# A change to a kernel

A Trainium2 kernel in raw Bass. Each change is traced through the code before it is run; then its result is given, and at the end why.

## The inputs

From the reference program:

~~~python
kernel_name = 'mk_decoder_postln_d1_seqx_r2_6d5044'
~~~

The reference program's inputs, by name, type and shape:

~~~text
x: float32 [8, 512, 512]
ctx_1024: float32 [8, 512, 512]
mask_BxS2_bk0: bool [8, 512]
L0_attn_qkv_w: float32 [512, 1536]
L0_attn_qkv_b: float32 [1536]
L0_attn_out_w: float32 [512, 512]
L0_attn_out_b: float32 [512]
L0_attn_norm1_w: float32 [512]
L0_attn_norm2_w: float32 [512]
L0_attn_mlp_w1: float32 [512, 2048]
L0_attn_mlp_b1: float32 [2048]
L0_attn_mlp_w2: float32 [2048, 512]
L0_attn_mlp_b2: float32 [512]
L0_xattn_ln_x_g: float32 [512]
L0_xattn_ln_x_b: float32 [512]
L0_xattn_ln_l_g: float32 [512]
L0_xattn_ln_l_b: float32 [512]
L0_xattn_q_gamma: float32 [64]
L0_xattn_k_gamma: float32 [64]
L0_xattn_W_q: float32 [512, 512]
L0_xattn_W_kv: float32 [512, 1024]
L0_xattn_W_out: float32 [512, 512]
L0_xattn_b_out: float32 [512]
L0_ffn_w_int8: int32 [512, 512]
L0_ffn_weight_scale: float32 []
L0_ffn_bias: float32 [512]
~~~

## The kernel

This version passes the check below. Parts that the changes do not touch are left out, as marked.

~~~python
from contextlib import ExitStack
import concourse.bass as bass
from concourse import mybir
F32 = mybir.dt.float32
F32R = mybir.dt.float32r
BF16 = mybir.dt.bfloat16
I32 = mybir.dt.int32
ACT = mybir.ActivationFunctionType
ALU = mybir.AluOpType
AX = mybir.AxisListType.X
P = 128
B, L, E = 8, 512, 512
TT = L // P
FT = E // P
H1, D1 = 16, 32
CH = P // D1
NC = H1 // CH
FF = 4 * E
GT = FF // P
H2, D2 = 8, 64
KV = 2 * L
KT = KV // P
SC = L + (L - P) + (L - 2 * P) + (L - 3 * P)
ROUND = 1.5 * 2 ** 23
def plan_banks(fills, before):
    per_turn = fills_of([bank for _, bank in fills])
    at, seen = {}, [0] * 8
    for name, bank in fills:
        at[name] = (bank, seen[bank])
        seen[bank] += 1
    def bank_of(name):
        return at[name][0]
    def count(name, i):
        bank, n = at[name]
        return before[bank] + i * per_turn[bank] + n + 1
    def count_first(bank, i):
        return before[bank] + i * per_turn[bank] + 1
    after = [before[k] + B * per_turn[k] for k in range(8)]
    return bank_of, count, count_first, after
def fills_of(banks):
    banks = list(banks)
    return [banks.count(k) for k in range(8)]
def plus(a, b):
    return [p + q for p, q in zip(a, b)]
def rows(dram, i):
    return dram[bass.ds(i * L, L), :].rearrange("(t p) e -> p t e", p=P)
def per_partition(vec):
    return vec.rearrange("(f p) -> p f", p=P)
def on_all_partitions(vec):
    return vec.rearrange("(a e) -> a e", a=1).to_broadcast([P, vec.shape[0]])
def layer_norm(sb, sem, tag, tiles, eps=1e-5):
# ... lines 52 to 54 left out
    rstd = sb(f"{tag}_rstd", [P, tiles])
    minus_half = sb(f"{tag}_minus_half", [P, tiles])
    stats_ready = sem(f"{tag}_stats_ready")
    aggr_ready = sem(f"{tag}_mean_var_ready")
    var_ready = sem(f"{tag}_var_eps_ready")
    rstd_ready = sem(f"{tag}_rstd_ready")
    preset = sem(f"{tag}_exponent_set")
    def measure(dve, x, t, i):
        dve.bn_stats(stats[:, t, :], x).then_inc(stats_ready, 1)
    def aggregate(dve, i):
        dve.wait_ge(stats_ready, i * tiles + tiles)
        dve.tensor_copy(var[:, :], stats[:, :, 1])
        for t in range(tiles):
            dve.bn_aggr(mean_var[:, t, :], stats[:, t, :]).then_inc(aggr_ready, 1)
        dve.wait_ge(aggr_ready, i * tiles + tiles)
        dve.tensor_scalar(var[:, :], mean_var[:, :, 1], eps, None, ALU.add).then_inc(var_ready, 1)
    def prepare(pool):
        pool.memset(minus_half[:, :], -0.5).then_inc(preset, 1)
        pool.wait_ge(preset, 1)
    def power(pool, i):
        pool.wait_ge(var_ready, i + 1)
        pool.tensor_tensor(rstd[:, :], var[:, :], minus_half[:, :], ALU.pow).then_inc(rstd_ready, 1)
    def apply(dve, out, x, t, i):
        if t == 0:
            dve.wait_ge(rstd_ready, i + 1)
        return dve.tensor_scalar(out, x, mean_var[:, t, 0:1], rstd[:, t:t + 1], ALU.subtract, ALU.mult)
    return {"measure": measure, "aggregate": aggregate, "prepare": prepare, "power": power, "apply": apply}
def three_products(pe, out, lhs, rhs, first, last):
    (lh, ll), (rh, rl) = lhs, rhs
    pe.matmul(out, ll, rh, start=first, stop=False)
# ... lines 85 to 110 stand in the diff
        b_qk = sb("b_qk", [P, 2 * FT])
        b_v = sb("b_v", [P, E])
# ... lines 113 to 345 stand in the diff
    LAG = 2
    SW = 1024
    fills = [(f"g{g}", 4 + g % 4) for g in range(GT)] + [(f"x{f}", 4 + f) for f in range(FT)]
    fills += [(f"y{t}", t) for t in range(TT)]
    full, free, start = banks
    bank_of, count, count_first, after = plan_banks(fills, plus(start, fills_of(4 + f for f in range(FT))))
    with ExitStack() as ctx:
        def sb(name, shape, dt=F32):
            return ctx.enter_context(nc.sbuf_tensor("m_" + name, shape, dt))
        bank = [ctx.enter_context(nc.psum_tensor(f"m_bank{k}", [P, 512], F32)) for k in range(8)]
        w1_h = sb("w1_h", [P, FT, FF], F32R)
        w1_l = sb("w1_l", [P, FT, FF], F32R)
        w2_h = sb("w2_h", [P, GT, E], F32R)
        w2_l = sb("w2_l", [P, GT, E], F32R)
        ident = sb("ident", [P, P])
        w_norm = sb("w_norm", [P, FT])
        b1 = sb("b1", [P, GT])
        b2 = sb("b2", [P, E])
        minus_half = sb("minus_half", [P, TT])
        H = sb("H", [P, TT, E])
        R = sb("R", [P, TT, E])
        HS = sb("HS", [P, TT, E])
        squares = sb("squares", [P, E])
        ss = sb("ss", [P, TT])
        ms = sb("ms", [P, TT])
        rstd = sb("rstd", [P, TT])
        xT_h = sb("xT_h", [P, FT, L], F32R)
        xT_l = sb("xT_l", [P, FT, L], F32R)
        g_f = sb("g_f", [P, RING, L])
        g_h = sb("g_h", [P, RING, L], F32R)
        g_l = sb("g_l", [P, RING, L], F32R)
        stage = R[:, :, :].rearrange("p t e -> p (t e)").rearrange("p (s n) -> p s n", s=2)
        norm = layer_norm(sb, sem, "m_norm", TT)
        loaded = sem("m_constants_loaded")
        preset = sem("m_exponent_set")
        w_loaded = [sem(f"m_weights_loaded{s}") for s in range(2)]
        w_rounded = sem("m_weights_high_ready")
        w_split = sem("m_weights_split")
        h_loaded = sem("m_h_loaded")
        x_loaded = sem("m_x_loaded")
# ... lines 386 to 389 left out
        xh_ready = sem("m_xT_high_ready")
        rh_ready = sem("m_residual_plus_h")
        rb_ready = sem("m_residual_ready")
# ... lines 393 to 399 left out
        pieces = []
        for k in range(FT):
            for s in range(FF // SW):
                c = slice(s * SW, (s + 1) * SW)
                pieces.append((mlp_w1[k * P:(k + 1) * P, c], w1_h[:, k, c], w1_l[:, k, c]))
        for k in range(0, GT, SW // E):
            src = mlp_w2[k * P:(k + SW // E) * P, :].rearrange("(k p) n -> p k n", p=P)
            pieces.append((src, w2_h[:, k:k + SW // E, :], w2_l[:, k:k + SW // E, :]))
        def staged(s, like):
            flat = stage[:, s % 2, :]
            return flat if len(like.shape) == 2 else flat.rearrange("p (k n) -> p k n", n=E)
        @block.sync
        def _(sp):
            for dst, src in ((ident[:, :], ident_d), (w_norm[:, :], per_partition(norm2_w)),
                             (b1[:, :], per_partition(mlp_b1)), (b2[:, :], on_all_partitions(mlp_b2))):
                sp.dma_start(dst, src, allow_slow_non_contiguous=True).then_inc(loaded, 16)
            sp.dma_start(H[:, :, :], rows(h_d, 0)).then_inc(h_loaded, 16)
            for s, (src, hi, _) in enumerate(pieces):
                if s >= 2:
                    sp.wait_ge(w_split, s - 1)
                sp.dma_start(staged(s, hi), src).then_inc(w_loaded[s % 2], 16)
            sp.wait_ge(w_split, len(pieces))
            sp.sem_inc(x1_stored, 1)
            with sp.Fori(0, B) as i:
                sp.wait_ge(x1_stored, i * 16 + 1)
                sp.dma_start(R[:, :, :], rows(x, i)).then_inc(x_loaded, 16)
                sp.wait_ge(hs_ready, i * TT + TT)
                sp.wait_ge(rh_ready, i * TT + TT)
                sp.dma_start(H[:, :, :], rows(h_d, (i + 1) % B)).then_inc(h_loaded, 16)
                sp.wait_ge(x1_ready, i * TT + TT)
                sp.dma_start(rows(x1_d, i), R[:, :, :]).then_inc(x1_stored, 16)
# ... lines 431 to 433 left out
        def _(pool):
            pool.memset(minus_half[:, :], -0.5).then_inc(preset, 1)
            norm["prepare"](pool)
            pool.wait_ge(preset, 1)
            pool.wait_ge(loaded, 16 * 4)
            def invert(i):
                pool.wait_ge(ms_ready, i + 1)
                pool.tensor_tensor(rstd[:, :], ms[:, :], minus_half[:, :], ALU.pow).then_inc(rstd_ready, 1)
            def low(g, i):
                pool.wait_ge(gh_ready, i * GT + g + 1)
                pool.tensor_tensor(g_l[:, g % RING, :], g_f[:, g % RING, :], g_h[:, g % RING, :].bitcast(F32),
                                   ALU.subtract).then_inc(gl_ready, 1)
            invert(0)
            with pool.Fori(0, B) as i:
                for g in range(GT):
                    low(g, i)
                    if g == 3:
                        pool.wait_ge(x_loaded, i * 16 + 16)
                        for t in range(TT):
                            pool.tensor_tensor(R[:, t, :], R[:, t, :], H[:, t, :], ALU.add).then_inc(rh_ready, 1)
                    if g == 4:
                        pool.wait_ge(rh_ready, i * TT + TT)
                        for t in range(TT):
                            pool.tensor_tensor(R[:, t, :], R[:, t, :], b2[:, :], ALU.add).then_inc(rb_ready, 1)
                    if g == 10:
                        invert(i + 1)
                norm["power"](pool, i)
        @block.scalar
        def _(act):
            act.wait_ge(loaded, 16 * 4)
            def square(i):
                act.wait_ge(h_loaded, i * 16 + 16)
                for t in range(TT):
                    if t:
                        act.wait_ge(ss_ready, i * TT + t)
                    act.activation(squares[:, :], H[:, t, :], ACT.Square, accum_out=ss[:, t:t + 1]).then_inc(ss_ready, 1)
            def evacuate(f, bank_full, count, i):
                act.wait_ge(bank_full, count)
                act.activation(xT_h[:, f, :], bank[4 + f][:, :], ACT.Copy, scale=w_norm[:, f:f + 1]).then_inc(xh_ready, 1)
            for s, (_, hi, _) in enumerate(pieces):
                act.wait_ge(w_loaded[s % 2], 16 * (s // 2 + 1))
                act.activation(hi, staged(s, hi), ACT.Copy).then_inc(w_rounded, 1)
            square(0)
            for f in range(FT):
                evacuate(f, full[4 + f], start[4 + f] + 1, 0)
            with act.Fori(0, B) as i:
                for g in range(GT):
# ... lines 481 to 484 left out
                    act.activation(g_f[:, g % RING, :], bank[bank_of(n)][:, :], ACT.Gelu_apprx_tanh, bias=b1[:, g:g + 1])\
                       .then_inc(free[bank_of(n)], 1)
                    if g == 6:
                        square(i + 1)
# ... lines 489 to 492 left out
        def _(dve):
            for s, (_, hi, lo) in enumerate(pieces):
                dve.wait_ge(w_rounded, s + 1)
                dve.tensor_tensor(lo, staged(s, hi), hi.bitcast(F32), ALU.subtract).then_inc(w_split, 1)
            dve.wait_ge(loaded, 16 * 4)
            def scale(i):
                dve.wait_ge(ss_ready, i * TT + TT)
                dve.tensor_scalar(ms[:, :], ss[:, :], 1.0 / E, 1e-6, ALU.mult, ALU.add).then_inc(ms_ready, 1)
                dve.wait_ge(rstd_ready, i + 1)
                for t in range(TT):
                    dve.tensor_scalar(HS[:, t, :], H[:, t, :], rstd[:, t:t + 1], None, ALU.mult).then_inc(hs_ready, 1)
            def evacuate_low(f, i):
                dve.wait_ge(xh_ready, i * FT + f + 1)
                dve.scalar_tensor_tensor(out=xT_l[:, f, :], in0=bank[4 + f][:, :], scalar=w_norm[:, f:f + 1],
                                         in1=xT_h[:, f, :].bitcast(F32), op0=ALU.mult, op1=ALU.subtract)\
# ... lines 508 to 511 left out
            with dve.Fori(0, B) as i:
# ... lines 513 to 521 left out
                dve.wait_ge(rb_ready, i * TT + TT)
# ... lines 523 to 532 left out
                for t in range(TT):
                    norm["apply"](dve, R[:, t, :], R[:, t, :], t, i).then_inc(x1_ready, 1)
        @block.tensor
        def _(pe):
            pe.wait_ge(loaded, 16 * 4)
            def transposes(f, i, bank_free):
                pe.wait_ge(free[4 + f], bank_free)
                pe.wait_ge(hs_ready, i * TT + TT)
                for t in range(TT):
                    ins = pe.transpose(bank[4 + f][:, t * P:(t + 1) * P], HS[:, t, f * P:(f + 1) * P], ident[:, :])
# ... lines 543 to 546 left out
            with pe.Fori(0, B) as i:
                def up(g):
# ... lines 549 to 555 left out
                    for f in range(FT):
                        ins = three_products(pe, out[:, :], (w1_h[:, f, c], w1_l[:, f, c]), (xT_h[:, f, :], xT_l[:, f, :]),
                                             f == 0, f == FT - 1)
                    ins.then_inc(full[bank_of(n)], 1)
                def down(g):
                    pe.wait_ge(gl_ready, i * GT + g + 1)
                    for t in range(TT):
# ... lines 563 to 566 left out
                        ins = three_products(pe, bank[bank_of(n)][:, :], (g_h[:, g % RING, c], g_l[:, g % RING, c]),
# ... lines 568 to 582 left out
def projection_phase(nc, sem, banks, x1_d, ctx_d, a, ident_d, q_d, k_d, v_d):
    N = 3 * TT
    W = H2 * D2
    SW = 1024
    turned = [(f"l{f}", f) for f in range(FT)] + [(f"c{f}", 4 + f) for f in range(FT)]
    fills = [(f"r{n}", n % 4) for n in range(N)] + [(f"v{n}", 4 + n % 4) for n in range(KT)]
    fills += turned + [(f"rT{j}", j % 8) for j in range(N)]
    full, free, start = banks
    bank_of, count, _, after = plan_banks(fills, plus(start, fills_of(range(8))))
    with ExitStack() as ctx:
        def sb(name, shape, dt=F32):
            return ctx.enter_context(nc.sbuf_tensor("p_" + name, shape, dt))
        bank = [ctx.enter_context(nc.psum_tensor(f"p_bank{k}", [P, 512], F32)) for k in range(8)]
# ... lines 596 to 599 left out
        ident = sb("ident", [P, P])
# ... lines 601 to 603 left out
        minus_half = sb("minus_half", [P, N * H2])
        XL = sb("XL", [P, TT, E])
        XC = sb("XC", [P, TT, E])
# ... lines 607 to 609 left out
        cT_h = sb("cT_h", [P, FT, L], F32R)
        cT_l = sb("cT_l", [P, FT, L], F32R)
        R = sb("R", [P, N, W])
        ssq = sb("ssq", [P, N, H2])
        rms = sb("rms", [P, N, H2])
        qT_h = sb("qT_h", [P, FT, L], F32R)
        qT_l = sb("qT_l", [P, FT, L], F32R)
        kT_h = sb("kT_h", [P, FT, KV], F32R)
        kT_l = sb("kT_l", [P, FT, KV], F32R)
        V = sb("V", [P, KT, H2, 2, D2], F32R)
        stage = R[:, 0:4, :].rearrange("p n w -> p (n w)").rearrange("p (s n) -> p s n", s=2)
        sq = t_f
        norm = layer_norm(sb, sem, "p_norm", 2 * TT)
        loaded = sem("p_constants_loaded")
        preset = sem("p_exponent_set")
        prepared = sem("p_gamma_scaled")
        w_loaded = [sem(f"p_weights_loaded{s}") for s in range(2)]
        w_rounded = sem("p_weights_high_ready")
        w_split = sem("p_weights_split")
        x_loaded = sem("p_x1_loaded")
# ... lines 630 to 635 left out
        rb_ready = sem("p_head_mean_square_ready")
        rms_ready = sem("p_head_rms_inverted")
        rn_ready = sem("p_rows_normalized")
        vh_ready = sem("p_values_high_ready")
# ... lines 640 to 643 left out
        consts = [(ident[:, :], ident_d),
# ... lines 645 to 649 left out
        pieces = []
        for k in range(FT):
            pieces.append((a['L0_xattn_W_kv'][k * P:(k + 1) * P, :], wkv_h[:, k, :], wkv_l[:, k, :]))
        for k in range(0, FT, SW // W):
            src = a['L0_xattn_W_q'][k * P:(k + SW // W) * P, :].rearrange("(k p) n -> p k n", p=P)
            pieces.append((src, wq_h[:, k:k + SW // W, :], wq_l[:, k:k + SW // W, :]))
        def staged(s, like):
            flat = stage[:, s % 2, :]
            return flat if len(like.shape) == 2 else flat.rearrange("p (k n) -> p k n", n=W)
# ... lines 659 to 793 left out
                def value_low(n):
                    b = f"v{n}"
                    dve.wait_ge(vh_ready, i * KT + n + 1)
                    dve.tensor_tensor(V[:, n, :, 1, :], bank[bank_of(b)][:, :].rearrange("p (h d) -> p h d", h=H2),
                                      V[:, n, :, 0, :].bitcast(F32), ALU.subtract).then_inc(free[bank_of(b)], 1)
# ... lines 799 to 868 left out
def cross_phase(nc, sem, banks, x1_d, mask_d, a, ident_d, q_d, k_d, v_d, out_d):
    RING = 4
# ... lines 871 to 882 left out
        order = [("s", 0, t) for t in range(TT)] if opening else []
# ... lines 884 to 896 left out
        fills, ring = [], 0
        for what, m, k in order:
# ... lines 899 to 904 left out
    full, free, start = banks
# ... lines 906 to 913 left out
        bank_of, count, _, _ = plan_banks(fills, before)
# ... lines 915 to 929 left out
    with ExitStack() as ctx:
        def sb(name, shape, dt=F32):
            return ctx.enter_context(nc.sbuf_tensor("c_" + name, shape, dt))
        ps = ctx.enter_context(nc.psum_tensor("c_ps", [P, 8, 512], F32))
        bank = [ps[:, k, :] for k in range(8)]
        wo_h = sb("wo_h", [P, FT, E], F32R)
        wo_l = sb("wo_l", [P, FT, E], F32R)
        w_out = sb("w_out", [P, FT, E])
        w_ffn = sb("w_ffn", [P, 3, FT, E], BF16)
        ident = sb("ident", [P, P])
        b_out = sb("b_out", [P, E])
# ... lines 941 to 945 left out
        minus_half = sb("minus_half", [P, TT])
# ... lines 947 to 950 left out
        pT_h = sb("pT_h", [P, RING, L], F32R)
        pT_l = sb("pT_l", [P, RING, L], F32R)
# ... lines 953 to 956 left out
        XB = sb("XB", [P, TT, E])
        XN = sb("XN", [P, TT, E])
# ... lines 959 to 969 left out
        loaded = sem("c_constants_loaded")
        preset = sem("c_pool_constants_set")
# ... lines 972 to 983 left out
        ph_ready = sem("c_pT_high_ready")
# ... lines 985 to 990 left out
        xb_ready = sem("c_x1_with_bias_ready")
# ... lines 992 to 995 left out
        xs_ready = sem("c_x2_scaled")
# ... lines 997 to 1003 left out
        consts = [(ident[:, :], ident_d),
                  (w_out[:, :, :], a['L0_xattn_W_out'].rearrange("(f p) n -> p f n", p=P)),
                  (b_out[:, :], on_all_partitions(a['L0_xattn_b_out'])), (b_ffn[:, :], on_all_partitions(a['L0_ffn_bias'])),
                  (w_scale[:, :], a['L0_ffn_weight_scale'].rearrange("(a e) -> a e", a=1).to_broadcast([P, 1])),
                  (w_int.bitcast(I32), a['L0_ffn_w_int8'].rearrange("(o p) d -> p o d", p=P)),
                  (mask_u8[:, :, :], mask_d.rearrange("(a b) l -> a b l", a=1))]
# ... lines 1010 to 1165 left out
                def invert(m, k):
                    n, at = f"s{m}.{k}", (m % 2) * TT + k
                    dve.wait_ge(free[bank_of(n)], count(n, i) + 1)
                    dve.reciprocal(psums[:, 1, at:at + 1], psums[:, 0, at:at + 1]).then_inc(inv_ready, 1)
# ... lines 1170 to 1335 left out
        def sem(name):
            return ctx.enter_context(nc.semaphore(name))
# ... lines 1338 to 1344 left out
        full = [sem(f"bank_full{k}") for k in range(8)]
        free = [sem(f"bank_free{k}") for k in range(8)]
# ... lines 1347 to 1350 left out
        used = projection_phase(nc, sem, (full, free, used), x1, context, a, a['ident'], q, k, v)
# ... lines 1352 to 1378 left out
~~~

## The check

Each version is built for the chip and then run in the instruction-level simulator with its race detector on. The run must end, and the outputs must be finite and agree with the reference within bounds. A version can fail by a data race, a semaphore race, a deadlock, NaN or inf, wrong values, a read of memory that it has not written, or a refusal by the build. The simulator fills memory that was never written with NaN and refuses most reads of bytes that still belong to an earlier tile. The race detector takes semaphore waits and drains, with what follows from them, as order. Queue order serves between TensorE's matmuls and transposes, except in the row-tile case below; on another engine it does not order a compute instruction's write after an earlier compute instruction's read, whatever the distance. It also counts as data races, when nothing orders them, two engines on one PSUM bank and 32-partition quadrant, reads included; two matmuls from different row tiles of one tiling mode into one bank and quadrant; and two Pool instructions in which different Q7 cores both read or both write the same 16 partitions, the cores being counted from each operand's start partition. A wait on an engine's compute instruction covers its earlier compute instructions. Most reads of SBUF or PSUM bytes last written under another tensor's name are refused, padding included.

## Change 1, to the kernel above

~~~diff
--- before.py
+++ after.py
@@ -85,26 +85,39 @@
     pe.matmul(out, lh, rl, start=False, stop=False)
     return pe.matmul(out, lh, rh, start=False, stop=last)
 def attention_phase(nc, sem, banks, x, qkv_w, qkv_b, out_w, out_b, norm1_w, ident_d, table_d, h_d):
-    def head_banks(h):
-        return [3 * (h % 2) + j for j in range(3)]
-    fills = [(f"x{f}", f) for f in range(FT)]
-    for c in range(NC):
-        fills += [(f"q{c}", 4 + (2 * c) % 4), (f"k{c}", 4 + (2 * c + 1) % 4)]
-    fills += [(f"v{t}", 4 + t) for t in range(TT)]
-    for h in range(H1 + 1):
-        if h < H1:
-            fills += [(f"s{h}.{j}", b) for j, b in enumerate(head_banks(h))]
+    SW = 1024
+    KEYS = ((0,), (1, 3), (2,))
+    SIZES = [sum(L - m * P for m in keys) for keys in KEYS]
+    STARTS = [sum(SIZES[:j]) for j in range(len(KEYS))]
+    order = [("q", 0), ("k", 0)]
+    for h in range(H1):
+        order.append(("s", h))
+        if h % CH == 1 and h > CH:
+            order.append(("n", h // CH - 1))
         if h:
-            fills.append((f"o{h - 1}", 6 + (h - 1) % 2))
-    fills += [(f"y{t}", t) for t in range(TT)]
+            order.append(("o", h - 1))
+        if h // CH < NC - 1 and h % CH < 2:
+            order.append(("kq"[h % CH], h // CH + 1))
+    order += [("o", H1 - 1), ("n", NC - 1)]
+    order += [("x", f) for f in range(FT)] + [("v", t) for t in range(TT)] + [("y", t) for t in range(TT)]
+    fills, ring = [], 0
+    for what, m in order:
+        if what == "s":
+            for j in range(len(KEYS)):
+                fills.append((f"s{m}.{j}", ring % 5))
+                ring += 1
+        elif what != "n":
+            fills.append((f"{what}{m}", {"q": 7, "k": 7, "o": 5 + m % 2, "x": m, "v": 4 + m, "y": m % 4}[what]))
     full, free, start = banks
-    bank_of, count, _, after = plan_banks(fills, start)
+    bank_of, count, _, after = plan_banks(fills, plus(start, fills_of(range(8))))
     with ExitStack() as ctx:
         def sb(name, shape, dt=F32):
             return ctx.enter_context(nc.sbuf_tensor("a_" + name, shape, dt))
         bank = [ctx.enter_context(nc.psum_tensor(f"a_bank{k}", [P, 512], F32)) for k in range(8)]
-        w_qkv = sb("w_qkv", [P, FT, 3 * E])
-        w_out = sb("w_out", [P, FT, E])
+        w_qkv_h = sb("w_qkv_h", [P, FT, 3 * E], F32R)
+        w_qkv_l = sb("w_qkv_l", [P, FT, 3 * E], F32R)
+        w_out_h = sb("w_out_h", [P, FT, E], F32R)
+        w_out_l = sb("w_out_l", [P, FT, E], F32R)
         ident = sb("ident", [P, P])
         table = sb("table", [P, L])
         w_norm = sb("w_norm", [P, FT])
@@ -113,233 +126,367 @@
         b_out = sb("b_out", [P, E])
         minus_half = sb("minus_half", [P, TT])
         X = sb("X", [P, TT, E])
-        XS = sb("XS", [P, TT, E])
-        XB = sb("XB", [P, TT, E])
+        R = sb("R", [P, TT, E])
         squares = sb("squares", [P, E])
         ss = sb("ss", [P, TT])
         ms = sb("ms", [P, TT])
         rstd = sb("rstd", [P, TT])
-        xT = sb("xT", [P, FT, L])
-        qT = sb("qT", [P, FT, L])
-        kz = sb("kz", [P, H1, L])
-        va = sb("va", [P, TT, H1, 2 * D1])
-        pT = sb("pT", [P, 2, SC])
-        o_top = sb("o_top", [P, 2, L])
-        o_norm = sb("o_norm", [P, 2, L])
-        cT = sb("cT", [P, FT, L])
-        loaded = sem("a_weights_loaded")
+        xT_h = sb("xT_h", [P, FT, L], F32R)
+        xT_l = sb("xT_l", [P, FT, L], F32R)
+        whole = sb("whole", [P, 2, L])
+        qT_h = sb("qT_h", [P, 2, L], F32R)
+        qT_l = sb("qT_l", [P, 2, L], F32R)
+        kz_h = sb("kz_h", [P, CH, L], F32R)
+        kz_l = sb("kz_l", [P, CH, L], F32R)
+        V = sb("V", [P, TT, H1, 3 * D1], F32R)
+        pT = sb("pT", [P, SC])
+        pT_h = sb("pT_h", [P, 2, SC], F32R)
+        pT_l = sb("pT_l", [P, 2, SC], F32R)
+        o_parts = [sb(f"o_part{k}", [P, L]) for k in range(3)]
+        cT_h = sb("cT_h", [P, FT, L], F32R)
+        cT_l = sb("cT_l", [P, FT, L], F32R)
+        stage = R[:, :, :].rearrange("p t e -> p (t e)").rearrange("p (s n) -> p s n", s=2)
+        loaded = sem("a_constants_loaded")
         preset = sem("a_constants_set")
+        w_loaded = [sem(f"a_weights_loaded{s}") for s in range(2)]
+        w_rounded = sem("a_weights_high_ready")
+        w_split = sem("a_weights_split")
         x_loaded = sem("a_x_loaded")
+        r_loaded = sem("a_residual_loaded")
         ss_ready = sem("a_squares_summed")
         ms_ready = sem("a_mean_square_ready")
         rstd_ready = sem("a_rstd_ready")
-        xb_ready = sem("a_residual_ready")
+        rb_ready = sem("a_residual_ready")
         xs_ready = sem("a_x_scaled")
-        on_step = sem("a_norm_inverted")
+        xh_ready = sem("a_xT_high_ready")
+        qh_ready = sem("a_q_high_ready")
+        ql_ready = sem("a_q_low_ready")
+        kh_ready = sem("a_k_high_ready")
+        kl_ready = sem("a_k_low_ready")
+        vh_ready = sem("a_v_high_ready")
+        vl_ready = sem("a_v_low_ready")
+        ph_ready = sem("a_p_high_ready")
+        pl_ready = sem("a_p_low_ready")
+        on_step = sem("a_normalization_step")
         c_ready = sem("a_c_chunk_ready")
-        ones_set = sem("a_ones_set")
         h_stored = sem("a_h_stored")
         block = ctx.enter_context(nc.Block())
+        consts = ((ident[:, :], ident_d), (table[:, :], table_d),
+                  (w_norm[:, :], per_partition(norm1_w)), (b_qk[:, :], per_partition(qkv_b[0:2 * E])),
+                  (b_v[:, :], on_all_partitions(qkv_b[2 * E:3 * E])), (b_out[:, :], on_all_partitions(out_b)))
+        pieces = []
+        for f in range(FT):
+            for c in (slice(0, SW), slice(SW, 3 * E)):
+                pieces.append((qkv_w[f * P:(f + 1) * P, c], w_qkv_h[:, f, c], w_qkv_l[:, f, c]))
+        for f in range(0, FT, SW // E):
+            src = out_w[f * P:(f + SW // E) * P, :].rearrange("(k p) n -> p k n", p=P)
+            pieces.append((src, w_out_h[:, f:f + SW // E, :], w_out_l[:, f:f + SW // E, :]))
+        def staged(s, like):
+            if len(like.shape) == 2:
+                return stage[:, s % 2, 0:like.shape[1]]
+            return stage[:, s % 2, :].rearrange("p (k n) -> p k n", n=E)
+        def head_rows(h):
+            return slice((h % CH) * D1, (h % CH + 1) * D1)
+        def piece(j):
+            return slice(STARTS[j], STARTS[j] + SIZES[j])
+        def pieces_done(i, h, j):
+            return (i * H1 + h) * len(KEYS) + j + 1
         @block.sync
         def _(sp):
-            for dst, src in ((ident[:, :], ident_d), (table[:, :], table_d),
-                             (w_norm[:, :], per_partition(norm1_w)), (b_qk[:, :], per_partition(qkv_b[0:2 * E])),
-                             (b_v[:, :], on_all_partitions(qkv_b[2 * E:3 * E])), (b_out[:, :], on_all_partitions(out_b)),
-                             (w_qkv[:, :, :], qkv_w.rearrange("(f p) n -> p f n", p=P)),
-                             (w_out[:, :, :], out_w.rearrange("(f p) n -> p f n", p=P))):
+            sp.dma_start(X[:, :, :], rows(x, 0)).then_inc(x_loaded, 16)
+            for dst, src in consts:
                 sp.dma_start(dst, src, allow_slow_non_contiguous=True).then_inc(loaded, 16)
+            for s, (src, hi, _) in enumerate(pieces):
+                if s >= 2:
+                    sp.wait_ge(w_split, s - 1)
+                sp.dma_start(staged(s, hi), src).then_inc(w_loaded[s % 2], 16)
+            sp.wait_ge(w_split, len(pieces))
             sp.sem_inc(h_stored, 1)
-            sp.dma_start(X[:, :, :], rows(x, 0)).then_inc(x_loaded, 16)
+            sp.wait_ge(full[FT - 1], start[FT - 1] + 1)
+            sp.dma_start(X[:, :, :], rows(x, 1)).then_inc(x_loaded, 16)
             with sp.Fori(0, B) as i:
-                sp.wait_ge(xs_ready, i * TT + TT)
-                sp.wait_ge(xb_ready, i * TT + TT)
-                sp.dma_start(X[:, :, :], rows(x, (i + 1) % B)).then_inc(x_loaded, 16)
-                for t in range(TT):
-                    n = f"y{t}"
-                    sp.wait_ge(free[bank_of(n)], count(n, i) + 1)
-                sp.dma_start(rows(h_d, i), XB[:, :, :]).then_inc(h_stored, 16)
+                sp.wait_ge(h_stored, i * 16 + 1)
+                sp.dma_start(R[:, :, :], rows(x, i)).then_inc(r_loaded, 16)
+                n = f"x{FT - 1}"
+                sp.wait_ge(full[bank_of(n)], count(n, i))
+                sp.dma_start(X[:, :, :], rows(x, (i + 2) % B)).then_inc(x_loaded, 16)
+                n = f"y{TT - 1}"
+                sp.wait_ge(free[bank_of(n)], count(n, i) + 1)
+                sp.dma_start(rows(h_d, i), R[:, :, :]).then_inc(h_stored, 16)
             sp.wait_ge(h_stored, 16 * B + 1)
-            sp.wait_ge(x_loaded, 16 * (B + 1))
+            sp.wait_ge(x_loaded, 16 * (B + 2))
         @block.gpsimd
         def _(pool):
-            nc.gpsimd.memset(minus_half[:, :], -0.5).then_inc(preset, 1)
-            for h in range(H1):
-                nc.gpsimd.memset(kz[:, h, :], 0.0).then_inc(preset, 1)
-            pool.wait_ge(preset, 1 + H1)
-            pool.wait_ge(loaded, 16 * 8)
-            with pool.Fori(0, B) as i:
+            pool.memset(minus_half[:, :], -0.5).then_inc(preset, 1)
+            for k in range(CH):
+                for kz in (kz_h, kz_l):
+                    pool.memset(kz[:, k, :].bitcast(F32), 0.0).then_inc(preset, 1)
+            for t in range(TT):
+                pool.memset(V[:, t, :, 2 * D1:3 * D1].bitcast(F32), 1.0).then_inc(preset, 1)
+            pool.wait_ge(preset, 1 + 2 * CH + TT)
+            pool.wait_ge(loaded, 16 * len(consts))
+            def invert(i):
                 pool.wait_ge(ms_ready, i + 1)
                 pool.tensor_tensor(rstd[:, :], ms[:, :], minus_half[:, :], ALU.pow).then_inc(rstd_ready, 1)
-                pool.wait_ge(x_loaded, i * 16 + 16)
-                pool.wait_ge(h_stored, i * 16 + 1)
-                for t in range(TT):
-                    pool.tensor_tensor(XB[:, t, :], X[:, t, :], b_out[:, :], ALU.add).then_inc(xb_ready, 1)
+            def value_low(t, i):
+                pool.wait_ge(vh_ready, i * TT + t + 1)
+                pool.tensor_tensor(V[:, t, :, D1:2 * D1], whole[:, t % 2, :].rearrange("p (h d) -> p h d", h=H1),
+                                   V[:, t, :, 0:D1].bitcast(F32), ALU.subtract).then_inc(vl_ready, 1)
+            invert(0)
+            for t in range(TT):
+                value_low(t, 0)
+            with pool.Fori(0, B) as i:
+                for what, m in order:
+                    if what == "q":
+                        pool.wait_ge(qh_ready, i * NC + m + 1)
+                        pool.tensor_tensor(qT_l[:, m % 2, :], whole[:, 0, :], qT_h[:, m % 2, :].bitcast(F32), ALU.subtract)\
+                            .then_inc(ql_ready, 1)
+                    elif what == "s":
+                        for j in range(len(KEYS)):
+                            pool.wait_ge(ph_ready, pieces_done(i, m, j))
+                            pool.tensor_tensor(pT_l[:, m % 2, piece(j)], pT[:, piece(j)], pT_h[:, m % 2, piece(j)].bitcast(F32),
+                                               ALU.subtract).then_inc(pl_ready, 1)
+                        if m == 3:
+                            invert(i + 1)
+                        if TT <= m < 2 * TT:
+                            t = m - TT
+                            if t == 0:
+                                pool.wait_ge(r_loaded, i * 16 + 16)
+                            pool.tensor_tensor(R[:, t, :], R[:, t, :], b_out[:, :], ALU.add).then_inc(rb_ready, 1)
+                    elif what == "v":
+                        value_low(m, i + 1)
         @block.scalar
         def _(act):
-            act.wait_ge(loaded, 16 * 8)
-            act.wait_ge(preset, 1 + H1)
-            with act.Fori(0, B) as i:
+            def square(i):
                 act.wait_ge(x_loaded, i * 16 + 16)
                 for t in range(TT):
                     if t:
                         act.wait_ge(ss_ready, i * TT + t)
                     act.activation(squares[:, :], X[:, t, :], ACT.Square, accum_out=ss[:, t:t + 1]).then_inc(ss_ready, 1)
-                for f in range(FT):
-                    n = f"x{f}"
-                    act.wait_ge(full[bank_of(n)], count(n, i))
-                    act.activation(xT[:, f, :], bank[bank_of(n)][:, :], ACT.Copy, scale=w_norm[:, f:f + 1])\
-                       .then_inc(free[bank_of(n)], 1)
-                for c in range(NC):
-                    n = f"q{c}"
-                    act.wait_ge(full[bank_of(n)], count(n, i))
-                    act.activation(qT[:, c, :], bank[bank_of(n)][:, :], ACT.Relu, bias=b_qk[:, c:c + 1])\
-                       .then_inc(free[bank_of(n)], 1)
-                    n = f"k{c}"
-                    act.wait_ge(full[bank_of(n)], count(n, i))
-                    for hh in range(CH):
-                        q = slice(hh * D1, (hh + 1) * D1)
-                        ins = act.activation(kz[q, c * CH + hh, :], bank[bank_of(n)][q, :], ACT.Relu,
-                                             bias=b_qk[q, FT + c:FT + c + 1])
-                    ins.then_inc(free[bank_of(n)], 1)
-                for h in range(H1):
-                    n, c = f"o{h}", h // CH
-                    q = slice((h % CH) * D1, (h % CH + 1) * D1)
-                    act.wait_ge(full[bank_of(n)], count(n, i))
-                    if h % CH == 0 and c >= 2:
-                        act.wait_ge(c_ready, i * NC + c - 1)
-                    act.activation(o_top[q, c % 2, :], bank[bank_of(n)][0:D1, :], ACT.Copy)
-                    act.activation(o_norm[q, c % 2, :], bank[bank_of(n)][D1:2 * D1, :], ACT.Copy)\
-                       .then_inc(free[bank_of(n)], 1)
+            def input_high(f, filled):
+                act.wait_ge(full[f], filled)
+                act.activation(xT_h[:, f, :], bank[f][:, :], ACT.Copy, scale=w_norm[:, f:f + 1]).then_inc(xh_ready, 1)
+            def value_high(t, filled):
+                act.wait_ge(free[4 + t], filled + 1)
+                act.activation(V[:, t, :, 0:D1], whole[:, t % 2, :].rearrange("p (h d) -> p h d", h=H1), ACT.Copy)\
+                   .then_inc(vh_ready, 1)
+            square(0)
+            act.wait_ge(loaded, 16 * len(consts))
+            for f in range(FT):
+                input_high(f, start[f] + 1)
+            for s, (_, hi, _) in enumerate(pieces):
+                act.wait_ge(w_loaded[s % 2], 16 * (s // 2 + 1))
+                act.activation(hi, staged(s, hi), ACT.Copy).then_inc(w_rounded, 1)
+            act.wait_ge(preset, 1 + 2 * CH + TT)
+            for t in range(TT):
+                value_high(t, start[4 + t] + 1)
+            with act.Fori(0, B) as i:
+                for what, m in order:
+                    n = f"{what}{m}"
+                    if what in ("q", "k"):
+                        col = m + (NC if what == "k" else 0)
+                        act.wait_ge(full[7], count(n, i))
+                        if m == 0:
+                            act.wait_ge(vl_ready, (i + 1) * TT)
+                        elif what == "q":
+                            act.wait_ge(ql_ready, i * NC + m)
+                        else:
+                            act.wait_ge(kl_ready, i * H1 + m * CH)
+                        act.activation(whole[:, "qk".index(what), :], bank[7][:, :], ACT.Relu, bias=b_qk[:, col:col + 1])\
+                           .then_inc(free[7], 1)
+                    elif what == "s":
+                        if m >= 2:
+                            o = f"o{m - 2}"
+                            act.wait_ge(full[bank_of(o)], count(o, i))
+                        for j in range(len(KEYS)):
+                            s = f"s{m}.{j}"
+                            act.wait_ge(free[bank_of(s)], count(s, i) + 1)
+                            act.activation(pT_h[:, m % 2, piece(j)], pT[:, piece(j)], ACT.Copy).then_inc(ph_ready, 1)
+                        if m == 2:
+                            square(i + 1)
+                    elif what == "o":
+                        act.wait_ge(full[bank_of(n)], count(n, i))
+                        if m % CH == 0 and m:
+                            act.wait_ge(c_ready, i * NC + m // CH)
+                        for k, part in enumerate(o_parts):
+                            ins = act.activation(part[head_rows(m), :], bank[bank_of(n)][k * D1:(k + 1) * D1, :], ACT.Copy)
+                        ins.then_inc(free[bank_of(n)], 1)
+                    elif what == "x":
+                        input_high(m, count(n, i))
+                    elif what == "v":
+                        value_high(m, count(n, i))
         @block.vector
         def _(dve):
             for k in range(8):
                 dve.sem_inc(free[k], 1)
-            for t in range(TT):
-                nc.vector.memset(va[:, t, :, D1:2 * D1], 1.0).then_inc(ones_set, 1)
-            dve.wait_ge(loaded, 16 * 8)
-            dve.wait_ge(ones_set, TT)
-            with dve.Fori(0, B) as i:
+            def scale(i):
                 dve.wait_ge(ss_ready, i * TT + TT)
                 dve.tensor_scalar(ms[:, :], ss[:, :], 1.0 / E, 1e-6, ALU.mult, ALU.add).then_inc(ms_ready, 1)
                 dve.wait_ge(rstd_ready, i + 1)
                 for t in range(TT):
-                    dve.tensor_scalar(XS[:, t, :], X[:, t, :], rstd[:, t:t + 1], None, ALU.mult).then_inc(xs_ready, 1)
-                for t in range(TT):
-                    n = f"v{t}"
-                    dve.wait_ge(full[bank_of(n)], count(n, i))
-                    dve.tensor_tensor(va[:, t, :, 0:D1], bank[bank_of(n)][:, :].rearrange("p (h d) -> p h d", h=H1),
-                                      b_v[:, :].rearrange("p (h d) -> p h d", h=H1), ALU.add).then_inc(free[bank_of(n)], 1)
-                def weigh(h):
-                    if h >= 2:
-                        n = f"o{h - 2}"
+                    dve.tensor_scalar(X[:, t, :], X[:, t, :], rstd[:, t:t + 1], None, ALU.mult).then_inc(xs_ready, 1)
+            def input_low(f, i):
+                dve.wait_ge(xh_ready, i * FT + f + 1)
+                dve.scalar_tensor_tensor(out=xT_l[:, f, :], in0=bank[f][:, :], scalar=w_norm[:, f:f + 1],
+                                         in1=xT_h[:, f, :].bitcast(F32), op0=ALU.mult, op1=ALU.subtract).then_inc(free[f], 1)
+            def values(t, i, filled):
+                dve.wait_ge(full[4 + t], filled)
+                if t >= 2:
+                    dve.wait_ge(vl_ready, i * TT + t - 1)
+                dve.tensor_tensor(whole[:, t % 2, :], bank[4 + t][:, :], b_v[:, :], ALU.add).then_inc(free[4 + t], 1)
+            dve.wait_ge(loaded, 16 * len(consts))
+            scale(0)
+            for f in range(FT):
+                input_low(f, 0)
+            for s, (_, hi, lo) in enumerate(pieces):
+                dve.wait_ge(w_rounded, s + 1)
+                dve.tensor_tensor(lo, staged(s, hi), hi.bitcast(F32), ALU.subtract).then_inc(w_split, 1)
+            dve.wait_ge(preset, 1 + 2 * CH + TT)
+            for t in range(TT):
+                values(t, 0, start[4 + t] + 1)
+            with dve.Fori(0, B) as i:
+                def split_keys(h):
+                    if h % CH == 0:
+                        dve.wait_ge(free[7], count(f"k{h // CH}", i) + 1)
+                    q = head_rows(h)
+                    dve.tensor_copy(kz_h[q, h % CH, :], whole[q, 1, :]).then_inc(kh_ready, 1)
+                    dve.wait_ge(kh_ready, i * H1 + h + 1)
+                    dve.tensor_tensor(kz_l[q, h % CH, :], whole[q, 1, :], kz_h[q, h % CH, :].bitcast(F32), ALU.subtract)\
+                       .then_inc(kl_ready, 1)
+                for what, m in order:
+                    n = f"{what}{m}"
+                    if what == "q":
+                        dve.wait_ge(free[7], count(n, i) + 1)
+                        dve.tensor_copy(qT_h[:, m % 2, :], whole[:, 0, :]).then_inc(qh_ready, 1)
+                    elif what == "k" and m == 0:
+                        for h in range(CH):
+                            split_keys(h)
+                    elif what == "s":
+                        for j, keys in enumerate(KEYS):
+                            s = f"s{m}.{j}"
+                            b, col, at = bank[bank_of(s)], 0, STARTS[j]
+                            dve.wait_ge(full[bank_of(s)], count(s, i))
+                            if m:
+                                dve.wait_ge(pl_ready, pieces_done(i, m - 1, j))
+                            for size in [L - k * P for k in keys]:
+                                ins = dve.tensor_tensor(pT[:, at:at + size], b[:, col:col + size], table[:, 0:size], ALU.mult)
+                                at, col = at + size, col + size
+                            ins.then_inc(free[bank_of(s)], 1)
+                        c, k = m // CH, m % CH
+                        if c + 1 < NC and k:
+                            for h in {1: (0, 1), 2: (2,), 3: (3,)}[k]:
+                                split_keys((c + 1) * CH + h)
+                        if m == 5:
+                            scale(i + 1)
+                    elif what == "n":
+                        for o in (f"o{m * CH + CH - 1}", f"o{m * CH + CH - 2}"):
+                            dve.wait_ge(free[bank_of(o)], count(o, i) + 1)
+                        top, low, norm = (part[:, :] for part in o_parts)
+                        s = (i * NC + m) * 5
+                        dve.tensor_scalar(norm, norm, 1e-6, None, ALU.add).then_inc(on_step, 1)
+                        dve.tensor_tensor(top, top, low, ALU.add).then_inc(on_step, 1)
+                        dve.wait_ge(on_step, s + 2)
+                        dve.reciprocal(norm, norm).then_inc(on_step, 1)
+                        dve.wait_ge(on_step, s + 3)
+                        dve.tensor_tensor(top, top, norm, ALU.mult).then_inc(on_step, 1)
+                        dve.wait_ge(on_step, s + 4)
+                        dve.tensor_copy(cT_h[:, m, :], top).then_inc(on_step, 1)
+                        dve.wait_ge(on_step, s + 5)
+                        dve.tensor_tensor(cT_l[:, m, :], top, cT_h[:, m, :].bitcast(F32), ALU.subtract).then_inc(c_ready, 1)
+                    elif what == "x":
+                        input_low(m, i + 1)
+                    elif what == "v":
+                        if m == 0:
+                            dve.wait_ge(ql_ready, i * NC + NC)
+                        values(m, i + 1, count(n, i))
+                    elif what == "y":
                         dve.wait_ge(full[bank_of(n)], count(n, i))
-                    at = 0
-                    for j, (b, sizes) in enumerate(zip(head_banks(h), ((L,), (L - P, P), (L - 2 * P,)))):
-                        n = f"s{h}.{j}"
-                        dve.wait_ge(full[b], count(n, i))
-                        col = 0
-                        for m in sizes:
-                            ins = dve.tensor_tensor(pT[:, h % 2, at:at + m], bank[b][:, col:col + m], table[:, 0:m], ALU.mult)
-                            at, col = at + m, col + m
-                        ins.then_inc(free[b], 1)
-                def normalize(c):
-                    last = f"o{c * CH + CH - 1}", f"o{c * CH + CH - 2}"
-                    for n in last:
-                        dve.wait_ge(free[bank_of(n)], count(n, i) + 1)
-                    b = c % 2
-                    s = i * 2 * NC + 2 * c
-                    dve.tensor_scalar(o_norm[:, b, :], o_norm[:, b, :], 1e-6, None, ALU.add).then_inc(on_step, 1)
-                    dve.wait_ge(on_step, s + 1)
-                    dve.reciprocal(o_norm[:, b, :], o_norm[:, b, :]).then_inc(on_step, 1)
-                    dve.wait_ge(on_step, s + 2)
-                    dve.tensor_tensor(cT[:, c, :], o_top[:, b, :], o_norm[:, b, :], ALU.mult).then_inc(c_ready, 1)
-                for h in range(H1):
-                    weigh(h)
-                    if h % CH == 1 and h > CH:
-                        normalize(h // CH - 1)
-                normalize(NC - 1)
-                dve.wait_ge(xb_ready, i * TT + TT)
-                for t in range(TT):
-                    n = f"y{t}"
-                    dve.wait_ge(full[bank_of(n)], count(n, i))
-                    dve.tensor_tensor(XB[:, t, :], bank[bank_of(n)][:, :], XB[:, t, :], ALU.add)\
-                       .then_inc(free[bank_of(n)], 1)
+                        if m == 0:
+                            dve.wait_ge(rb_ready, i * TT + TT)
+                        dve.tensor_tensor(R[:, m, :], bank[bank_of(n)][:, :], R[:, m, :], ALU.add)\
+                           .then_inc(free[bank_of(n)], 1)
         @block.tensor
         def _(pe):
-            pe.wait_ge(loaded, 16 * 8)
+            pe.wait_ge(loaded, 16 * len(consts))
+            def turn_input(f, i, emptied):
+                pe.wait_ge(free[f], emptied)
+                pe.wait_ge(xs_ready, i * TT + TT)
+                for t in range(TT):
+                    ins = pe.transpose(bank[f][:, t * P:(t + 1) * P], X[:, t, f * P:(f + 1) * P], ident[:, :])
+                ins.then_inc(full[f], 1)
+            def project_values(t, emptied):
+                pe.wait_ge(free[4 + t], emptied)
+                c, w = slice(t * P, (t + 1) * P), slice(2 * E, 3 * E)
+                for f in range(FT):
+                    ins = three_products(pe, bank[4 + t][:, :], (xT_h[:, f, c], xT_l[:, f, c]),
+                                         (w_qkv_h[:, f, w], w_qkv_l[:, f, w]), f == 0, f == FT - 1)
+                ins.then_inc(full[4 + t], 1)
+            for f in range(FT):
+                turn_input(f, 0, start[f] + 1)
+            for f in range(FT):
+                pe.wait_ge(free[f], start[f] + 2)
+            pe.wait_ge(w_split, len(pieces))
+            pe.wait_ge(preset, 1 + 2 * CH + TT)
+            for t in range(TT):
+                project_values(t, start[4 + t] + 1)
             with pe.Fori(0, B) as i:
-                def open_bank(n):
-                    pe.wait_ge(free[bank_of(n)], count(n, i))
-                    return bank[bank_of(n)]
-                for f in range(FT):
-                    n = f"x{f}"
-                    out = open_bank(n)
-                    pe.wait_ge(xs_ready, i * TT + TT)
-                    for t in range(TT):
-                        ins = pe.transpose(out[:, t * P:(t + 1) * P], XS[:, t, f * P:(f + 1) * P], ident[:, :])
-                    ins.then_inc(full[bank_of(n)], 1)
-                for f in range(FT):
-                    n = f"x{f}"
-                    pe.wait_ge(free[bank_of(n)], count(n, i) + 1)
-                for c in range(NC):
-                    for which in range(2):
-                        n = "qk"[which] + str(c)
-                        out = open_bank(n)
-                        col = which * E + c * P
+                for what, m in order:
+                    n = f"{what}{m}"
+                    if what in ("q", "k"):
+                        pe.wait_ge(free[7], count(n, i))
+                        col = slice("qk".index(what) * E + m * P, "qk".index(what) * E + (m + 1) * P)
                         for f in range(FT):
-                            ins = pe.matmul(out[:, :], w_qkv[:, f, col:col + P], xT[:, f, :], start=f == 0, stop=f == FT - 1)
+                            ins = three_products(pe, bank[7][:, :], (w_qkv_h[:, f, col], w_qkv_l[:, f, col]),
+                                                 (xT_h[:, f, :], xT_l[:, f, :]), f == 0, f == FT - 1)
+                        ins.then_inc(full[7], 1)
+                    elif what == "s":
+                        if m % CH == 0:
+                            pe.wait_ge(ql_ready, i * NC + m // CH + 1)
+                        pe.wait_ge(kl_ready, i * H1 + m + 1)
+                        c = (m // CH) % 2
+                        for j, keys in enumerate(KEYS):
+                            s = f"s{m}.{j}"
+                            pe.wait_ge(free[bank_of(s)], count(s, i))
+                            col = 0
+                            for t in keys:
+                                size, k, q = L - t * P, slice(t * P, (t + 1) * P), slice(t * P, L)
+                                ins = three_products(pe, bank[bank_of(s)][:, col:col + size],
+                                                     (kz_h[:, m % CH, k], kz_l[:, m % CH, k]),
+                                                     (qT_h[:, c, q], qT_l[:, c, q]), True, True)
+                                col += size
+                            ins.then_inc(full[bank_of(s)], 1)
+                    elif what == "o":
+                        b = bank[bank_of(n)]
+                        pe.wait_ge(free[bank_of(n)], count(n, i))
+                        pe.wait_ge(pl_ready, pieces_done(i, m, len(KEYS) - 1))
+                        if m == 0:
+                            pe.wait_ge(vl_ready, (i + 1) * TT)
+                        for part in (pT_l, pT_h):
+                            at = 0
+                            for t in [t for keys in KEYS for t in keys]:
+                                size = L - t * P
+                                ins = pe.matmul(b[0:3 * D1, t * P:L], V[:, t, m, :], part[:, m % 2, at:at + size],
+                                                start=part is pT_l and at == 0, stop=part is pT_h and at + size == SC,
+                                                skip_group_check=True)
+                                at += size
                         ins.then_inc(full[bank_of(n)], 1)
-                for t in range(TT):
-                    n = f"v{t}"
-                    out = open_bank(n)
-                    for f in range(FT):
-                        ins = pe.matmul(out[:, :], xT[:, f, t * P:(t + 1) * P], w_qkv[:, f, 2 * E:3 * E],
-                                        start=f == 0, stop=f == FT - 1)
-                    ins.then_inc(full[bank_of(n)], 1)
-                def scores(h):
-                    for n in ((f"q{h // CH}", f"k{h // CH}") if h % CH == 0 else ()):
-                        pe.wait_ge(free[bank_of(n)], count(n, i) + 1)
-                    m = 0
-                    for j, keys in enumerate(((0,), (1, 3), (2,))):
-                        n = f"s{h}.{j}"
-                        out = open_bank(n)
-                        col = 0
-                        for m in keys:
-                            size = L - m * P
-                            ins = pe.matmul(out[:, col:col + size], kz[:, h, m * P:(m + 1) * P], qT[:, h // CH, m * P:L],
-                                            start=True, stop=True)
-                            col += size
+                    elif what == "x":
+                        turn_input(m, i + 1, count(n, i))
+                    elif what == "v":
+                        if m == 0:
+                            for f in range(FT):
+                                x_f = f"x{f}"
+                                pe.wait_ge(free[f], count(x_f, i) + 1)
+                        project_values(m, count(n, i))
+                    elif what == "y":
+                        pe.wait_ge(free[bank_of(n)], count(n, i))
+                        if m == 0:
+                            pe.wait_ge(c_ready, i * NC + NC)
+                        c = slice(m * P, (m + 1) * P)
+                        for f in range(FT):
+                            ins = three_products(pe, bank[bank_of(n)][:, :], (cT_h[:, f, c], cT_l[:, f, c]),
+                                                 (w_out_h[:, f, :], w_out_l[:, f, :]), f == 0, f == FT - 1)
                         ins.then_inc(full[bank_of(n)], 1)
-                def values(h):
-                    n = f"o{h}"
-                    out = open_bank(n)
-                    for j in range(3):
-                        s = f"s{h}.{j}"
-                        pe.wait_ge(free[bank_of(s)], count(s, i) + 1)
-                    at = 0
-                    for k, m in enumerate((0, 1, 3, 2)):
-                        size = L - m * P
-                        ins = pe.matmul(out[0:2 * D1, m * P:L], va[:, m, h, :], pT[:, h % 2, at:at + size],
-                                        start=k == 0, stop=k == TT - 1, skip_group_check=True)
-                        at += size
-                    ins.then_inc(full[bank_of(n)], 1)
-                    return ins
-                for h in range(H1 + 1):
-                    if h < H1:
-                        scores(h)
-                    if h == 1:
-                        for t in range(TT):
-                            n = f"v{t}"
-                            pe.wait_ge(free[bank_of(n)], count(n, i) + 1)
-                    if h:
-                        values(h - 1)
-                for t in range(TT):
-                    n = f"y{t}"
-                    out = open_bank(n)
-                    pe.wait_ge(c_ready, i * NC + NC)
-                    for f in range(FT):
-                        ins = pe.matmul(out[:, :], cT[:, f, t * P:(t + 1) * P], w_out[:, f, :], start=f == 0, stop=f == FT - 1)
-                    ins.then_inc(full[bank_of(n)], 1)
     return after
 def mlp_phase(nc, sem, banks, x, h_d, norm2_w, mlp_w1, mlp_b1, mlp_w2, mlp_b2, ident_d, x1_d):
     RING = 4
~~~

### Trace

1. The hunks, in order.
 - Fills: `head_banks` goes. A list `order` drives Pool, ACT, DVE and PE. Score banks are `ring % 5`, `o` is on 5 and 6, `q`/`k` on 7, `x` on 0–3, `v` on 4–7, `y` on 0–3. `plan_banks` gets `plus(start, fills_of(range(8)))`.
 - Buffers: weights, `xT`, `qT`, `kz`, `pT`, `cT` become F32R high/low pairs. `V` has 3·D1 columns per head, `whole` is a shared staging tile, `o_parts` replaces `o_top`/`o_norm`, and `stage` is a view of `R`.
 - Semaphores: about thirteen more in this phase.
 - SP: weights staged in ten pieces, X prefetched one batch ahead, `R` reloaded for the residual.
 - Pool: memsets, `invert`, `value_low`, low parts of q and p, residual plus bias.
 - ACT: squares, high parts, `whole` for q/k, copies of `o`.
 - DVE: `scale`, low parts, score weighting, key splits, normalization, `y`.
 - PE: `three_products` everywhere, a prologue for batch 0, then `order`.

2. Space, in bytes per partition. Weights are 49152 + 16384 = 65536. Constants are 512 + 2048 + 16 + 32 + 2048 + 2048 + 16 = 6720. `X`, `R`, `squares` and three small tiles are 8192 + 8192 + 2048 + 48 = 18480. `xT` 16384, `whole` 4096, `qT` 8192, `kz` 16384, `V` 24576, `pT` 5120, `pT_h`/`pT_l` 20480, `o_parts` 6144, `cT` 16384. The total is 208496, against about 208 KiB usable in the Trainium skill's SBUF page. It fits by about 4,300 bytes.

3. Bank counts. The prologue fills each bank once: `x{f}` in 0–3, `v{t}` in 4–7. This equals `fills_of(range(8))`, so `count(n, 0)` starts at `start + 2`. Each fill gets one increment of `free`: DVE for x, v, s, y and ACT for q, k, o. PE waits for the earlier fill's release each time. The counts close.

4. Weight staging. Pieces are 4·2 + 2 = 10. Piece s reuses slot `s % 2` after `sp.wait_ge(w_split, s - 1)`, meaning piece s−2 has been subtracted, and DVE's subtraction itself waited for `w_rounded`. `R` is loaded only after `w_split` reaches 10 and `h_stored` reaches 1. This closes.

5. X. `sp.wait_ge(full[FT - 1], start[FT - 1] + 1)` means the transposes of batch 0 are finished before X is overwritten. `square(i + 1)` waits for 16(i+2): 32 at i=0, 144 at i=7, with ten loads in all, matching `16 * (B + 2)`. This closes.

6. Is `whole` overwritten early? ACT's q/k with m=0 wait `vl_ready` ≥ 4(i+1). A later q waits `ql_ready`, a later k waits `kl_ready` ≥ 16i+4m. DVE's `v0` waits `ql_ready` ≥ 4i+4. For slot 1 the last key read, head 15, precedes PE's `s15` through `kl_ready`, and DVE has waited for `full` of `s15`. This closes.

7. PE groups. In `s{m}.1`, the product at columns 0–383 completes its three matmuls before the second `start=True` clears the bits of the bank, so nothing is lost. In `o`, only the first `pT_l` matmul, t=0 over all 512 columns, has start; the rest accumulate on set bits. This closes.

8. The weighting chain for scores, by hand at i=0. DVE at head m, piece j:
 `if m: dve.wait_ge(pl_ready, pieces_done(i, m - 1, j))`
 With `pieces_done` = 3(16i+h)+j+1, head 5 needs `pl_ready` ≥ 13, 14, 15. Those increments come only from Pool's `s` branch: head 0 gives 1–3, head 3 gives 10–12, head 4 gives 13–15.

9. Where do the next batch's statistics sit in this chain? ACT runs `square(i + 1)` after head 2: `ss_ready` goes from 4 to 8, needing only `x_loaded` ≥ 32. Pool, after its three low pieces of head 3, runs
 `if m == 3: invert(i + 1)`
 which begins `pool.wait_ge(ms_ready, i + 1)` with argument 1, so `ms_ready` ≥ 2. DVE increments `ms_ready` only in `scale`: once from `scale(0)` in the prologue, then from
 `if m == 5: scale(i + 1)`
 which stands after the weighting loop of head 5.

10. Do the two positions agree? Pool stands at `ms_ready` ≥ 2 with `pl_ready` = 12 and its value 1 for `ms_ready`. DVE finishes head 4, whose waits are 10, 11, 12: met. The splits for heads 4–7 came in heads 1–3, so nothing holds head 4. At head 5, piece 0, DVE waits `pl_ready` ≥ 13. That increment belongs to head 4 in Pool's stream, behind `invert(1)`. Pool waits for `scale(1)`, which is behind head 5's weighting in DVE's stream.

11. Can another instruction break the loop? `ms_ready` has no other increment in this phase, and `pl_ready` has no other than the quoted Pool one. Each engine's waits are met in its own stream order, so Pool cannot reach head 4 early. The prologue `invert(0)` used the first `ms_ready` increment. The cycle is closed: Pool on DVE, DVE on Pool. PE, ACT and SP then run out of met waits too.

12. Is anything met before it? The prologue gets through: `scale(0)` needs `ss_ready` 4, `invert(0)` follows, PE turns X, ACT and DVE split it, then weights, then values. PE's `o0` waits `pl_ready` ≥ 3, and `n0` would come only after head 5 on DVE. Heads 0–4 show no missing order: `pT` is rewritten only after `pl_ready`, and `pT_h` only after `full` of `o{m-2}`.

13. Remaining places, briefly. `o_parts` rewrites wait `c_ready`; `on_step` has five increments per chunk, matching `s = (i * NC + m) * 5`. F32R tiles memset through `.bitcast(F32)` carry exact 0 and 1; the Trainium skill does not say that this is refused, and it remains a small doubt about the build.

14. Weighing. The crossed waits of `invert(i + 1)` at Pool's head 3 and `scale(i + 1)` at DVE's head 5 stop the first trip on every schedule, with no data-dependent part. A refusal over the bitcast memsets is only possible. The forecast is a hang in batch 0, around heads 4 and 5.

Verdict before the run: it deadlocks (chance of passing: 3 in 100).

### Result

The version deadlocked.

~~~text
DeadlockException: Deadlock detected!
simulate(): machine quiescent with 26 timeline(s) still parked — deadlock:
  core 0 I-1086: parked on SemWait { wait: SyncWait { sync_type: semaphore, id: 137, ant_name: Some("a_p_low_ready"), wait_mode: sem_ge_reg, wait_value: None, wait_reg: Some("DVE_tmp_1083") }, receive_overhead_ns: 7 }
  core 0 I-1901: parked on SemWait { wait: SyncWait { sync_type: semaphore, id: 137, ant_name: Some("a_p_low_ready"), wait_mode: sem_ge_reg, wait_value: None, wait_reg: Some("PE_tmp_1898") }, receive_overhead_ns: 29 }
  core 0 I-231: parked on SemWait { wait: SyncWait { sync_type: semaphore, id: 125, ant_name: Some("a_mean_square_ready"), wait_mode: sem_ge_reg, wait_value: None, wait_reg: Some("Pool_tmp_228") }, receive_overhead_ns: 35 }
[cut]
~~~

## Trying a fix

Steps 8 to 11 found this. `I-231` is Pool on `a_mean_square_ready`, in head 3's `invert(i + 1)`. `I-1086` is DVE on `a_p_low_ready`, at head 5. `I-1901` is PE on `a_p_low_ready`, at `o4`. The inversion belongs after head 5's low parts, matching `scale`; the list is cut.

~~~diff
--- before.py
+++ after.py
@@ -247,5 +247,5 @@
                             pool.tensor_tensor(pT_l[:, m % 2, piece(j)], pT[:, piece(j)], pT_h[:, m % 2, piece(j)].bitcast(F32),
                                                ALU.subtract).then_inc(pl_ready, 1)
-                        if m == 3:
+                        if m == 5:
                             invert(i + 1)
                         if TT <= m < 2 * TT:
~~~

Pool now produces the low parts of heads 4 and 5 before waiting for `ms_ready`. DVE can weigh head 5, enter `scale(i + 1)` and receive `rstd_ready` with no wait pointing back. Normalization and `o4` follow. No count or buffer changes. Later batches, never reached before, could still hide a race or wrong values, but the printed waits over `whole`, `V`, `pT` and the banks close when followed around the loop. Chance of passing: 88 in 100.

The patched version passed the check.

The run confirms that this move alone breaks the cycle, in all eight trips; the patched version was not run on a chip. It cures the fault and adds no wait, giving up only the early place of the inversion among heads 3 to 5. By the code, `scale(i + 1)` at head 3 would also do (not run). Placing the three waits at Pool's head 3, DVE's head 5 and PE's `o4` rests on the code's order, since the message prints neither a head nor an awaited count.

## Why change 1 failed

The rule comes from the code's wait counts: an in-order stream may wait for another only where the producer needs nothing that still stands behind that wait. Before the change, Pool's `pow` opened each trip right after DVE's mean square, and no `pl_ready` existed. A chip would hang as well: the Trainium skill's page on hangs names an unsatisfiable set of semaphore waits as a cause.

The trace in hindsight. The forecast was right. Step 10 decided it, with step 11 closing the cycle; its 12 against 13, and `ms_ready` 1 against 2, recount correctly.

Three steps are false in detail. Step 9 says `square(i + 1)` is "needing only `x_loaded` ≥ 32". It also waits `ss_ready` 5, 6 and 7 through `act.wait_ge(ss_ready, i * TT + t)`, on its own increments, so nothing changes. Step 1 says PE uses `three_products` everywhere, but `x` uses `pe.transpose` and `o` plain `pe.matmul` calls, as step 7 reads them. Step 13 says that `o_parts` rewrites wait `c_ready`, but `if m % CH == 0 and m:` skips head 0; in a later batch that head is ordered through other waits, such as PE's `c_ready` wait before `y0`. None of them touches the forecast.

The first result settles step 13's doubt: the build took the memsets through `.bitcast(F32)`, since the simulator ran. It also shows that the space of step 2 fits. The patched version's pass bears out the bank counts and buffer waits of steps 3 to 7 over the later batches, which the failing version never reached.

To carry over. When work, such as a later batch's, is interleaved into several engines' in-order streams, write down for each wait the head at which the producing engine issues its increment, and check that no engine reaches its wait before work that the producer itself still awaits.
